# A change to a kernel

A Trainium2 kernel in raw Bass. Each change is traced through the code before it is run; then its result is given, and at the end why.

## The inputs

From the reference program:

~~~python
kernel_name = 'mk_vit_tower_cls_d1_tok_img1024_r4_c891e0'
~~~

The reference program's inputs, by name, type and shape:

~~~text
x: float32 [8, 3, 128, 128]
cls_tok: float32 [1, 1, 256]
L0_tok_W: float32 [768, 256]
L0_attn_Wq: float32 [256, 256]
L0_attn_bq: float32 [256]
L0_attn_Wk: float32 [256, 256]
L0_attn_bk: float32 [256]
L0_attn_Wv: float32 [256, 256]
L0_attn_bv: float32 [256]
L0_attn_Wpos: float32 [256, 256]
L0_attn_Wf: float32 [256, 256]
L0_attn_bf: float32 [256]
L0_attn_u: float32 [16, 16]
L0_attn_v: float32 [16, 16]
L0_attn_gamma: float32 [256]
L0_attn_beta: float32 [256]
L0_ffn_gate_w: float32 [256, 8]
L0_ffn_w1: float32 [8, 256, 512]
L0_ffn_b1: float32 [8, 512]
L0_ffn_w2: float32 [8, 512, 256]
L0_ffn_b2: float32 [8, 256]
L0_ffn_ln_g: float32 [8, 256]
L0_ffn_ln_b: float32 [8, 256]
~~~

## The kernel

This version passes the check below. Parts that the changes do not touch are left out, as marked.

~~~python
from contextlib import ExitStack
import concourse.bass as bass
from concourse import mybir
F32 = mybir.dt.float32
F32R = mybir.dt.float32r
U32 = mybir.dt.uint32
ALU = mybir.AluOpType
ACT = mybir.ActivationFunctionType
AX = mybir.AxisListType.X
P = 128
B = 8
NP = 64
S = NP + 1
D = 256
DC = D // P
H = 16
HD = D // H
QH = 4
NQ = H // QH
T = B * NP // P
FP = 3 * 16 * 16
KP = FP // P
E = 8
F = 2 * D
FC = F // P
HALF = B + T // 2 * P
NT = 2 * HALF
EPS = 1e-5
EPS_FFN = 1e-6
QC = QH * S
def column(n):
    return 0 if n == T else B + (n - 2) * P if n >= 2 else HALF + B + n * P
# ... lines 33 to 35 left out
    def put(name, a):
        nonlocal n
        a = np.asarray(a, np.float32)
        full = np.zeros((P, a.shape[1]), np.float32)
        full[:a.shape[0]] = a
        at[name] = (n, n + a.shape[1])
        n += a.shape[1]
        parts.append(full)
# ... lines 44 to 66 left out
PARAMS = ["bq", "bk", "bv", "u", "v", "gamma", "beta"]
def build(nc, consts, params, xp, cls_tok, tok_w, wq, wk, wv, wpos, wf, bf, gate_w, w1, b1t, w2, b2,
          ln_g, ln_b, out, at):
    with ExitStack() as ctx:
        def sb(name, shape, dt=F32):
            return ctx.enter_context(nc.sbuf_tensor(name, shape, dt))
        def sem(name):
            return ctx.enter_context(nc.semaphore(name))
        C = sb("C", [P, consts.shape[1]])
        def const(name, rows=P):
            return C[0:rows, at[name][0]:at[name][1]]
        ident = const("ident")
        PAR = sb("PAR", [P, len(PARAMS) * DC])
        def par(name, g):
            k = PARAMS.index(name) * DC + g
            return PAR[:, k:k + 1]
# ... lines 83 to 174 left out
        with nc.sbuf_tensor("arena", [P, kq_n + pt_n + 2 * (em_n + 2 * sc_n + H * NP)], F32) as arena:
# ... lines 176 to 188 left out
        HIGH = T * P + B
# ... lines 190 to 193 left out
        psum = ctx.enter_context(nc.psum_tensor("psum", [P, 8, 512], F32))
        scratch = nc.dram_tensor("shift_scratch", [T * P * (S + 1) * H], F32, kind="Internal")
# ... lines 196 to 203 left out
        names = """
            ones zeros bias2 hps hsb hbf var1 rstd1 xn tz xnT pos_ps p_sb p_quad qps q_ev vps v_ev kps k_ev
            k_quad z_cls cls_qk cls_v q0_ev k0_ev v0_ev z_spread emb_ps emb_a emb_v emb_out
            ac_ps added maxed subbed exped summed recip normed clsac_ps cls_max cls_exp cls_norm
            tables pad cls_bd cls_sub e0 tcls_ps tcls_ev te_ps te_ev te0_ps te0_ev pv_ps pv_ev wf_ps h2 h2cls wfcls_ps
            var2 rstd2 xt tx_ps tx_h tx_l gw_split gate_ps gate_sb tops diff dexp wE wET_ps wET wcol_ps
# ... lines 210 to 214 left out
        sems = {n: sem("s_" + n) for n in names}
        block = ctx.enter_context(nc.Block())
        @block.sync
        def _(sp):
# ... lines 219 to 239 left out
            for t in range(T):
# ... lines 241 to 245 left out
                if t >= 2:
                    sp.wait_ge(sems["added"], t - 1)
                src = bass.AP(scratch, t * P * em_n + (S - 1) * H, [[NP * em_n, 2], [S * H, NP], [1, S * H]])
                sp.dma_start(shifted[:, t % 2, :, :].rearrange("p j h -> p (j h)"), src).then_inc(s_shift_in[t % 2], 16)
# ... lines 250 to 254 left out
            def load_w1(e, p, n):
                sp.wait_ge(sems["w1h"], e - 1)
                sp.wait_ge(sems["w1l"], e - 1)
                sp.dma_start(w1_raw[:, p, :].rearrange("p (k n) -> p k n", k=DC),
                             w1[bass.ds(e, 1)].rearrange("o (k p) n -> p (o k) n", p=P)).then_inc(s_w1raw[p], 16)
            def load_w2(e, p, n):
                sp.wait_ge(sems["w2h"], e - 1)
                sp.wait_ge(sems["w2l"], e - 1)
                sp.dma_start(w2_raw[:, p, :].rearrange("p (k n) -> p k n", k=FC),
                             w2[bass.ds(e, 1)].rearrange("o (k p) n -> p (o k) n", p=P)).then_inc(s_w2raw[p], 16)
# ... lines 265 to 279 left out
        def keys(pool, t, quad):
            pool.wait_ge(sems["k_ev"], 2 * (t + 1))
            if t == 0:
                pool.wait_ge(sems["k0_ev"], DC)
            for b in (2 * t, 2 * t + 1):
                for g in range(DC):
                    nc.gpsimd.tensor_tensor(k_quad[:, b, g, :, :],
                                            kT[:, g, b, :].unsqueeze(1).to_broadcast([P, QH, S]),
                                            quad.to_broadcast([P, QH, S]), ALU.mult)\
                        .then_inc(sems["k_quad"], 1)
        def split_w1(eng, e, p, landed):
            eng.wait_ge(s_w1raw[p], landed)
            eng.wait_ge(sems["w1h"], e + 1)
            nc.gpsimd.tensor_tensor(w1_l[:, p, :], w1_raw[:, p, :], w1_h[:, p, :].bitcast(F32), ALU.subtract)\
                .then_inc(sems["w1l"], 1)
        def split_w2(eng, e, p, landed):
            eng.wait_ge(s_w2raw[p], landed)
            eng.wait_ge(sems["w2h"], e + 1)
            nc.gpsimd.tensor_tensor(w2_l[:, p, :], w2_raw[:, p, :], w2_h[:, p, :].bitcast(F32), ALU.subtract)\
                .then_inc(sems["w2l"], 1)
        def w1_high(act, e, p, landed):
            act.wait_ge(s_w1raw[p], landed)
            if not isinstance(e, int) or e >= 2:
                act.wait_ge(sems["hid_ps"], FC * (e - 1))
                act.wait_ge(sems["w1l"], e - 1)
            nc.scalar.activation(w1_h[:, p, :], w1_raw[:, p, :], ACT.Copy).then_inc(sems["w1h"], 1)
        def w2_high(act, e, p, landed):
            act.wait_ge(s_w2raw[p], landed)
            if not isinstance(e, int) or e >= 2:
                act.wait_ge(sems["o_ps"], (T + 1) * (e - 1))
                act.wait_ge(sems["w2l"], e - 1)
            nc.scalar.activation(w2_h[:, p, :], w2_raw[:, p, :], ACT.Copy).then_inc(sems["w2h"], 1)
        def tx_high(act, n):
            rows = P if n < T else B
            c0 = column(n)
            act.wait_ge(sems["tx_ps"], n + 1)
            nc.scalar.activation(xT_h[:, :, c0:c0 + rows],
                                 psum[:, 4 + n % 2, 0:DC * rows].rearrange("p (k n) -> p k n", k=DC), ACT.Copy)\
                .then_inc(sems["tx_h"], 1)
# ... lines 319 to 321 left out
            def link(ins):
                chain[0] += 1
                ins.then_inc(sems["gchain"], 1)
                pool.wait_ge(sems["gchain"], chain[0])
# ... lines 326 to 328 left out
            def rsqrt(col, rows, n, signal, src, dst):
                nc.gpsimd.tensor_tensor(dst, src, C[0:rows, at["power"][0]:at["power"][0] + n], ALU.pow)\
                    .then_inc(sems[signal], 1)
            def normalise(t):
                pool.wait_ge(sems["recip"], t + 1)
                if t >= 2:
                    pool.wait_ge(sems["te_ps"], 2 * (t - 1))
                    pool.wait_ge(sems["te0_ps"], t - 1)
                nc.gpsimd.tensor_tensor(prob[:, t % 2, :, :], score[:, t % 2, :, 1:S],
                                        ri[:, t % 2, :].unsqueeze(2).to_broadcast([P, H, NP]), ALU.mult)\
                    .then_inc(sems["normed"], 1)
                nc.gpsimd.tensor_tensor(prob0[:, t % 2, :], score[:, t % 2, :, 0], ri[:, t % 2, :], ALU.mult)\
                    .then_inc(sems["normed"], 1)
# ... lines 342 to 358 left out
            def rstd2(n):
                pool.wait_ge(sems["var2"], n + 1)
                rsqrt(n, P, 1, "rstd2", var[:, n:n + 1], rstd[:, n:n + 1])
# ... lines 362 to 372 left out
            def plus_b2(e, p):
                if not isinstance(e, int) or e >= 2:
                    pool.wait_ge(sems["r"], T * (e - 1))
                nc.gpsimd.tensor_tensor(xb[:, p, :, :], xn[:, :, :],
                                        b2_rows[:, bass.ds(e, 1), :].to_broadcast([P, T, D]), ALU.add)\
                    .then_inc(sems["xb"], 1)
            def scale_of(e, p, t0=0, n=T, done=0):
                pool.wait_ge(sems["sq"], T * e + t0 + n)
                ts = slice(t0, t0 + n)
                nc.gpsimd.tensor_tensor(e_var[:, p, ts], sq_sum[:, p, ts], const("eps")[:, ts], ALU.add)\
                    .then_inc(sems["escale"], 1)
                pool.wait_ge(sems["escale"], 3 * e + done + 1)
                nc.gpsimd.tensor_tensor(e_rstd[:, p, ts], e_var[:, p, ts],
                                        C[:, at["power"][0]:at["power"][0] + n], ALU.pow)\
                    .then_inc(sems["escale"], 1)
                pool.wait_ge(sems["escale"], 3 * e + done + 2)
                nc.gpsimd.tensor_tensor(e_scale[:, p, ts], e_rstd[:, p, ts], wE_of(e)[:, ts], ALU.mult)\
                    .then_inc(sems["escale"], 1)
            def wE_of(e):
                return wE_d[:, 0:T, bass.ds(e, 1)].rearrange("p t o -> p (t o)")
# ... lines 393 to 398 left out
            def slot(e, p, k):
                if not isinstance(e, int) or e + 1 < E:
                    split_w2(pool, e + 1, 1 - p, 16 * (k + 1 + p))
                if not isinstance(e, int) or e + 2 < E:
                    split_w1(pool, e + 2, p, 16 * (k + 2))
                if not isinstance(e, int) or e + 1 < E:
                    plus_b2(e + 1, 1 - p)
                scale_of(e, p)
# ... lines 407 to 412 left out
            def bias_of(e, i, t0):
                p = e % 2
                pool.wait_ge(sems["negm"], T * (e + 1))
                pool.wait_ge(sems["escale"], 3 * (e + 1) + 3 * i)
                nc.gpsimd.tensor_tensor(last_bias[:, i, t0:T], neg_mean[:, p, t0:T], e_scale[:, p, t0:T], ALU.mult)\
                    .then_inc(sems["last_bias"], 1)
            def add_tile(e, t, y, n):
                pool.wait_ge(sems["last_y"], n + 1)
                nc.gpsimd.tensor_tensor(y, y, g_rows[:, e, :], ALU.mult).then_inc(sems["last_g"], 1)
                pool.wait_ge(sems["last_g"], n + 1)
                if e == E - 2:
                    pool.wait_ge(sems["p2"], T * (E - 3) + t + 1)
                else:
                    pool.wait_ge(sems["last_acc"], 2)
                nc.gpsimd.tensor_tensor(acc[:, t, :], acc[:, t, :], y, ALU.add).then_inc(sems["last_acc"], 1)
# ... lines 428 to 448 left out
            def norm_turned(n):
                act.wait_ge(sems["tz"], n + 2)
                if n >= 2:
                    act.wait_ge(sems["vps"], n - 1)
                for k in range(DC):
                    nc.scalar.activation(xnT[:, n % 2, k, :, :, :],
                                         psum[:, 4 + n % 2, k * P:(k + 1) * P]
                                         .rearrange("p (i s) -> p i s", i=2).unsqueeze(2)
                                         .to_broadcast([P, 2, 2, NP]), ACT.Identity, scale=par("gamma", k), bias=par("beta", k))\
                        .then_inc(sems["xnT"], 1)
            def exponential(t):
                act.wait_ge(sems["subbed"], t + 1)
                nc.scalar.activation(score[:, t % 2, :, :], score[:, t % 2, :, :], ACT.Exp,
                                     scale=1.0 / float(D) ** 0.5).then_inc(sems["exped"], 1)
# ... lines 463 to 493 left out
            def turned(t):
                for half in range(2):
                    act.wait_ge(sems["te_ps"], 2 * t + half + 1)
                    for i in range(2):
                        nc.scalar.activation(probT[:, 2 * t + i, 4 * half:4 * half + 4, 1:S],
                                             psum[:, 4 + half, :].rearrange("p (h i s) -> p h i s", h=4, i=2)[:, :, i, :],
                                             ACT.Copy).then_inc(sems["te_ev"], 1)
            def key0_turned(t):
                act.wait_ge(sems["te0_ps"], t + 1)
                nc.scalar.activation(probT_cls[:, 2 * t:2 * t + 2, 1:S],
                                     psum[0:H, 7, 3 * P:4 * P].rearrange("p (i s) -> p i s", i=2), ACT.Copy)\
                    .then_inc(sems["te0_ev"], 1)
# ... lines 506 to 543 left out
            def hidden(e, p, m):
                act.wait_ge(sems["hid_ps"], FC * e + m + 1)
                if not isinstance(e, int) or e >= 1:
                    act.wait_ge(sems["hsplit"], 2 * (FC * (e - 1) + m + 1))
                if not isinstance(e, int) or e >= 2:
                    act.wait_ge(sems["o_ps"], (T + 1) * (e - 1))
                for dst in (hid[:, m, :], hid_lh[:, p, m, HIGH:HIGH + NT]):
                    nc.scalar.activation(dst.rearrange("p (a n) -> p a n", a=2),
                                         psum[:, 2 * (m % 2):2 * (m % 2) + 2, 0:HALF], ACT.Gelu,
                                         bias=b1_cols[:, bass.ds(e, 1), m]).then_inc(sems["gelu"], 1)
            def square(e, p, t):
                act.wait_ge(sems["negm"], T * e + t + 1)
                if not isinstance(e, int) or T * e + t > 1:
                    act.wait_ge(sems["sq"], T * e + t - 1)
                nc.scalar.activation(sq_junk[t % 2], res[:, p, t, :], ACT.Square, bias=neg_mean[:, p, t:t + 1],
                                     accum_out=sq_sum[:, p, t:t + 1]).then_inc(sems["sq"], 1)
            for m in range(FC):
                hidden(0, 0, m)
            def cls_row(e):
                act.wait_ge(sems["o_ps"], (T + 1) * e + (1 if isinstance(e, int) and e == E - 1 else T + 1))
                nc.scalar.activation(cls_rows[:, bass.ds(e, 1), :].rearrange("p o d -> p (o d)"),
                                     psum[0:2 * B, 7 if isinstance(e, int) and e == E - 1 else 6, 0:D], ACT.Copy)\
                    .then_inc(sems["cls_row"], 1)
            def slot(e, p, k):
                for m in range(FC):
                    hidden(e + 1, 1 - p, m)
                    if m == 0 and (not isinstance(e, int) or e >= 1):
                        cls_row(e - 1)
                    if m >= 1:
                        square(e, p, m - 1)
                    if m == 0:
                        w2_high(act, e + 1, 1 - p, 16 * (k + 1 + p))
                    if m == 1 and (not isinstance(e, int) or e + 2 < E):
                        w1_high(act, e + 2, p, 16 * (k + 2))
                square(e, p, FC - 1)
# ... lines 579 to 584 left out
            def last_tile(e, i, t, y):
                p = e % 2
                act.wait_ge(sems["last_bias"], i + 1)
                nc.scalar.activation(y, res[:, p, t, :], ACT.Identity, scale=e_scale[:, p, t:t + 1],
                                     bias=last_bias[:, i, t:t + 1]).then_inc(sems["last_y"], 1)
# ... lines 590 to 603 left out
        def _(dve):
            chain = [0]
            nc.vector.memset(ones[:, :], 1.0).then_inc(sems["ones"], 1)
            def link(ins):
                chain[0] += 1
                ins.then_inc(sems["vchain"], 1)
                dve.wait_ge(sems["vchain"], chain[0])
            def norm1(x, rows, n):
                link(nc.vector.bn_stats(stats[0:rows, n, :], x))
                link(nc.vector.bn_aggr(mv[0:rows, n, :], stats[0:rows, n, :]))
                nc.vector.tensor_scalar(var[0:rows, n:n + 1], mv[0:rows, n, 1:2], 1.0 + EPS, EPS * EPS,
                                        ALU.mult, ALU.add).then_inc(sems["var1"], 1)
            def scale1(x, dst, rows, n, count):
                dve.wait_ge(sems["rstd1"], count)
                nc.vector.tensor_scalar(dst, x, mv[0:rows, n, 0:1], rstd[0:rows, n:n + 1], ALU.subtract, ALU.mult)\
                    .then_inc(sems["xn"], 1)
# ... lines 620 to 625 left out
            def scores(t):
                p = t % 2
                dve.wait_ge(sems["ac_ps"], t + 1)
                dve.wait_ge(s_shift_in[t % 2], 16 * (t // 2 + 1))
                if t >= 2:
                    dve.wait_ge(sems["normed"], 2 * (t - 1))
                nc.vector.tensor_tensor(score[:, p, :, :].rearrange("p (q h) j -> p q h j", q=NQ),
                                        psum[:, 0:NQ, 0:QC].rearrange("p q (h j) -> p q h j", h=QH),
                                        shifted[:, p, :, :].rearrange("p j (q h) -> p q h j", q=NQ), ALU.add)\
                    .then_inc(sems["added"], 1)
            def less_maximum(t):
                p = t % 2
                dve.wait_ge(sems["added"], t + 1)
                nc.vector.tensor_reduce(mx[:, p, :], score[:, p, :, :], AX, ALU.max).then_inc(sems["maxed"], 1)
                dve.wait_ge(sems["maxed"], t + 1)
                nc.vector.tensor_tensor(score[:, p, :, :], score[:, p, :, :],
                                        mx[:, p, :].unsqueeze(2).to_broadcast([P, H, S]), ALU.subtract)\
                    .then_inc(sems["subbed"], 1)
            def sums(t):
                p = t % 2
                dve.wait_ge(sems["exped"], t + 1)
                nc.vector.tensor_reduce(rs[:, p, :], score[:, p, :, :], AX, ALU.add).then_inc(sems["summed"], 1)
                dve.wait_ge(sems["summed"], t + 1)
                nc.vector.reciprocal(ri[:, p, :], rs[:, p, :]).then_inc(sems["recip"], 1)
            def tile_norm(t):
                dve.wait_ge(sems["hsb"], t + 1)
                norm1(h_tok[:, t, :], P, t)
            def tile_scale(t):
                scale1(h_tok[:, t, :], xn[:, t, :], P, t, t + 2)
            def spread_next():
                dve.wait_ge(sems["q_ev"], 4 * T)
                for g in range(DC):
                    first = qvT[:, g, :].rearrange("p (b n) -> p b n", b=B)[:, :, 0:1]
                    nc.vector.tensor_tensor(z_next[:, g, :, :],
                                            const("head")[:, g * H:(g + 1) * H].unsqueeze(1).to_broadcast([P, B, H]),
                                            first.to_broadcast([P, B, H]), ALU.mult).then_inc(sems["z_spread"], 1)
# ... lines 662 to 738 left out
            def norm2_scale(n):
                rows = P if n < T else B
                h = h_tok[:, n, :] if n < T else h_cls[:, :]
                x = xn[:, n, :] if n < T else xn_cls[:, :]
                dve.wait_ge(sems["rstd2"], n + 1)
                nc.vector.tensor_scalar(x, h, mv[0:rows, n, 0:1], rstd[0:rows, n:n + 1], ALU.subtract, ALU.mult)\
                    .then_inc(sems["xt"], 1)
            def tx_low(n):
                rows = P if n < T else B
                c0 = column(n)
                dve.wait_ge(sems["tx_h"], n + 1)
                nc.vector.tensor_tensor(xT_l[:, :, c0:c0 + rows],
                                        psum[:, 4 + n % 2, 0:DC * rows].rearrange("p (k n) -> p k n", k=DC),
                                        xT_h[:, :, c0:c0 + rows].bitcast(F32), ALU.subtract).then_inc(sems["tx_l"], 1)
# ... lines 753 to 804 left out
            def hsplit(e, p, m):
                dve.wait_ge(sems["gelu"], 2 * (FC * e + m + 1))
                if not isinstance(e, int) or e >= 2:
                    dve.wait_ge(sems["o_ps"], (T + 1) * (e - 1))
                nc.vector.tensor_tensor(hid_lh[:, p, m, T * P:HIGH], hid[:, m, 0:B],
                                        hid_lh[:, p, m, HIGH:HIGH + B].bitcast(F32), ALU.subtract)\
                    .then_inc(sems["hsplit"], 1)
                nc.vector.tensor_tensor(hid_lh[:, p, m, 0:T * P].rearrange("p (a n) -> p a n", a=2),
                                        hid[:, m, :].rearrange("p (a n) -> p a n", a=2)[:, :, B:],
                                        hid_lh[:, p, m, HIGH:].bitcast(F32)
                                        .rearrange("p (a n) -> p a n", a=2)[:, :, B:], ALU.subtract)\
                    .then_inc(sems["hsplit"], 1)
# ... lines 817 to 843 left out
            def residual(e, p, t):
                last = isinstance(e, int) and e == E - 1
                dve.wait_ge(sems["o_ps"], (T + 1) * e + t + (2 if last else 1))
                if t == 0:
                    dve.wait_ge(sems["xb"], e + 1)
                nc.vector.scalar_tensor_tensor(res[:, p, t, :], psum[:, 4 + t % 2, 0:D], 1.0, xb[:, p, t, :],
                                               ALU.mult, ALU.add, accum_out=res_sum[:, p, t:t + 1])\
                    .then_inc(sems["r"], 1)
                dve.wait_ge(sems["r"], T * e + t + 1)
                nc.vector.tensor_scalar(neg_mean[:, p, t:t + 1], res_sum[:, p, t:t + 1], -1.0 / D, None, ALU.mult)\
                    .then_inc(sems["negm"], 1)
# ... lines 855 to 873 left out
            def start_acc(t):
                dve.wait_ge(sems["lnb_ps"], t + 1)
                nc.vector.tensor_tensor(acc[:, t, :], psum[:, 6 + t % 2, 0:D], h_tok[:, t, :], ALU.add)\
                    .then_inc(sems["acc0"], 1)
            def class_rows():
                dve.wait_ge(sems["wcol_ps"], 1)
                nc.vector.tensor_tensor_reduce(wcol_x[:, :], psum[0:E * B, 7, D:D + E], const("expert", E * B), 1.0, 0.0,
                                               ALU.mult, ALU.add, wcol[:, :]).then_inc(sems["wsel"], 1)
                dve.wait_ge(sems["wsel"], 1)
                nc.vector.tensor_scalar(wsel[:, :], const("imageof", E * B), wcol[:, :], None, ALU.mult)\
                    .then_inc(sems["wsel"], 1)
                dve.wait_ge(s_clsrows, 16 * 3)
                nc.vector.tensor_tensor(x_cls[:, :], psum[0:E * B, 7, 0:D], b2_cls[:, :], ALU.add)\
                    .then_inc(sems["x_cls"], 1)
            def slot(e, p, k):
                for m in range(FC):
                    hsplit(e + 1, 1 - p, m)
                    if isinstance(e, int) and e == 0 and m < 2:
                        start_acc(2 * m)
                        start_acc(2 * m + 1)
                    residual(e, p, m)
                    if not isinstance(e, int) or e >= 1:
                        add_expert(e - 1, 1 - p, m)
                    if isinstance(e, int) and e == 0 and m == 2:
                        class_rows()
# ... lines 899 to 931 left out
        def _(pe):
            mm = nc.tensor.matmul
            def raise_clock(n, bank, c0=0):
                for _ in range(n):
                    mm(psum[:, bank, c0:c0 + P], ones[:, :], ones[:, :], start=True, stop=True)
            pe.wait_ge(sems["ones"], 1)
            raise_clock(8, 7)
            def embed(t):
                pe.wait_ge(s_xp[t], 16)
                if t == T - 1:
                    pe.wait_ge(sems["p_quad"], DC)
                for k in range(KP):
                    if t == 0 and k % (KP // 2) == 0:
                        pe.wait_ge(s_wtok[k // (KP // 2)], 16)
                    last = mm(psum[:, t, 0:D], xp_sb[:, t, k * P:(k + 1) * P], w_tok[:, k, :],
                              start=(k == 0), stop=(k == KP - 1))
                last.then_inc(sems["hps"], 1)
            def turn_xn(t):
                p = t % 2
                pe.wait_ge(sems["xn"], t + 2)
                if t == 1:
                    pe.wait_ge(sems["xnT"], DC)
                if t >= 2:
                    pe.wait_ge(sems["k_ev"], 2 * (t - 1))
                for k in range(DC):
                    last = nc.tensor.transpose(psum[:, 4 + p, k * P:(k + 1) * P], xn[:, t, k * P:(k + 1) * P], ident)
                last.then_inc(sems["tz"], 1)
            def content(t):
                pe.wait_ge(sems["k_quad"], 4 * (t + 1))
                if t + 1 < T:
                    pe.wait_ge(sems["emb_a"], 2 * (t + 2))
                    pe.wait_ge(sems["emb_v"], 2 * (t + 2))
                else:
                    pe.wait_ge(sems["added"], t)
                for q in range(NQ):
                    rows = slice((q % 2) * NP, (q % 2 + 1) * NP)
                    for i in range(2):
                        last = mm(psum[i * NP:(i + 1) * NP, q, 0:QC],
                                  quT[rows, q // 2, t * P + i * NP:t * P + (i + 1) * NP],
                                  k_quad[rows, 2 * t + i, q // 2, :, :].rearrange("p h s -> p (h s)"),
                                  start=True, stop=True)
                last.then_inc(sems["ac_ps"], 1)
# ... lines 974 to 1004 left out
            def positions(t):
                pe.wait_ge(sems["q_ev"], 4 * (t + 1))
                if t >= 2:
                    pe.wait_ge(sems["added"], t - 1)
                for q in range(NQ):
                    if t == 0:
# ... lines 1011 to 1015 left out
                    rows = slice((q % 2) * NP, (q % 2 + 1) * NP)
                    mm(psum[:, q, 0:QC], qvT[rows, q // 2, t * P:(t + 1) * P],
                       p_quad[rows, q // 2, :, :].rearrange("p h s -> p (h s)"), start=True, stop=True)\
                        .then_inc(sems["emb_ps"], 1)
            embed(0)
            embed(1)
            pe.wait_ge(s_const, 16)
            pe.wait_ge(s_wp, 16)
            pe_T = const("pe")
            for g in range(DC):
                for k in range(DC):
                    last = mm(psum[:, T - 1, D + g * S:D + (g + 1) * S], w_p[:, k, g * P:(g + 1) * P],
                              pe_T[:, k * S:(k + 1) * S], start=(k == 0), stop=(k == DC - 1))
            last.then_inc(sems["pos_ps"], 1)
            pe.wait_ge(sems["xn"], 1)
            for k in range(DC):
                last = nc.tensor.transpose(psum[:, 5, k * B:(k + 1) * B], xn_cls[:, k * P:(k + 1) * P],
                                           ident[0:B, 0:B])
            last.then_inc(sems["tz"], 1)
            embed(2)
            turn_xn(0)
            pe.wait_ge(s_wqk, 32)
            pe.wait_ge(sems["xnT"], DC)
            for c, w in enumerate((w_q, w_k)):
                for g in range(DC):
                    for k in range(DC):
                        last = mm(psum[:, 6, (c * DC + g) * B:(c * DC + g + 1) * B], w[:, k, g * P:(g + 1) * P],
                                  xnT_cls[:, k, :], start=(k == 0), stop=(k == DC - 1))
            last.then_inc(sems["cls_qk"], 1)
            pe.wait_ge(s_wv, 16)
            for k in range(DC):
                last = mm(psum[0:H, 7, 0:D], xnT_cls[:, k, 0:1].to_broadcast([P, H]), w_v[:, k, :],
                          start=(k == 0), stop=(k == DC - 1))
            last.then_inc(sems["cls_v"], 1)
            embed(3)
            def class_content():
                pe.wait_ge(sems["z_spread"], 2 * DC)
                pe.wait_ge(sems["k_ev"], 2 * T)
                pe.wait_ge(sems["q_ev"], 4 * T)
                pe.wait_ge(sems["v_ev"], T)
                for half in range(2):
                    for g in range(DC):
                        mm(psum[:, 6 + half, 0:4 * S], z_cls[:, g, :, :].rearrange("p b h -> p (b h)"),
                           kT[:, g, 4 * half:4 * half + 4, :].rearrange("p b s -> p (b s)"),
                           start=(g == 0), stop=(g == DC - 1))
            def class_positions():
                pe.wait_ge(sems["z_spread"], 3 * DC)
                for g in range(DC):
                    mm(psum[:, 7, 4 * S:4 * S + 1], z_last[:, g, :, :].rearrange("p b h -> p (b h)"), pT[:, g, S - 1:S],
                       start=(g == 0), stop=(g == DC - 1))
                for g in range(DC):
                    last = mm(psum[:, 7, 4 * S + 2:5 * S], z_next[:, g, :, :].rearrange("p b h -> p (b h)"),
                              pT[:, g, 0:S - 2], start=(g == 0), stop=(g == DC - 1))
                last.then_inc(sems["clsac_ps"], 1)
            def turn_classes():
                pe.wait_ge(sems["cls_norm"], 1)
                nc.tensor.transpose(psum[:, 7, 0:P], p_cls[:, :, :].rearrange("p a s -> p (a s)"), ident)
                pe.wait_ge(sems["e0"], 1)
                mm(psum[0:H, 7, P:P + B], const("headof"), e_cls0[:, :], start=True, stop=True)\
                    .then_inc(sems["tcls_ps"], 1)
            def turn(t):
                p = t % 2
                pe.wait_ge(sems["normed"], 2 * (t + 1))
                if t == 0:
                    pe.wait_ge(sems["k_ev"], 2 * T)
                for half in range(2):
                    if t >= 1:
                        pe.wait_ge(sems["te_ev"], 4 * t)
                    for n in range(4):
                        pair = 4 * half + n
                        last = nc.tensor.transpose(psum[:, 4 + half, n * P:(n + 1) * P],
                                                   prob[:, p, 2 * pair:2 * pair + 2, :].rearrange("p h j -> p (h j)"), ident)
                    last.then_inc(sems["te_ps"], 1)
            def turn_0(t):
                p = t % 2
                if t == 0:
                    pe.wait_ge(sems["tcls_ev"], 3)
                else:
                    pe.wait_ge(sems["pv_ev"], 4 * t)
                nc.tensor.transpose(psum[0:H, 7, 3 * P:4 * P], prob0[:, p, :], ident).then_inc(sems["te0_ps"], 1)
            def values(t):
                pe.wait_ge(sems["te_ev"], 4 * (t + 1))
                pe.wait_ge(sems["te0_ev"], t + 1)
                for g in range(DC):
                    for i in range(2):
                        b = 2 * t + i
                        c0 = (2 * g + i) * S
                        mm(psum[:, 7, c0:c0 + S], v0_row[:, g * P:(g + 1) * P], probT_cls[:, b, :],
                           start=True, stop=False, skip_group_check=True)
                        for c in range(4):
                            pair = 4 * g + c
                            last = mm(psum[32 * c:32 * c + 32, 7, c0:c0 + S], v_pair[:, b, 32 * pair:32 * pair + 32],
                                      probT[:, b, pair, :], start=False, stop=(c == 3), skip_group_check=True)
                last.then_inc(sems["pv_ps"], 1)
            def project(t):
                if t == 0:
                    pe.wait_ge(s_wf, 16)
                elif t < T:
                    pe.wait_ge(sems["h2"], t)
                else:
                    pe.wait_ge(sems["added"], T)
                pe.wait_ge(sems["pv_ev"], 4 * t + 2 if t < T else 4 * T)
                rows, bank = (P, 6) if t < T else (B, 0)
                for k in range(DC):
                    x = outT[:, k, 2 * t:2 * t + 2, :].rearrange("p i s -> p (i s)") if t < T else outT_cls[:, k, :]
                    last = mm(psum[0:rows, bank, 0:D], x, w_f[:, k, :], start=(k == 0), stop=(k == DC - 1))
                last.then_inc(sems["wf_ps"], 1)
            def turn_x(n):
                rows = P if n < T else B
                if n >= 2:
                    pe.wait_ge(sems["tx_l"], n - 1)
                x = xn[:, n, :] if n < T else xn_cls[:, :]
                pe.wait_ge(sems["xt"], n + 1)
                pe.wait_ge(sems["te_ev"], 4 * T)
                for k in range(DC):
                    last = nc.tensor.transpose(psum[:, 4 + n % 2, k * rows:(k + 1) * rows], x[:, k * P:(k + 1) * P],
                                               ident[0:rows, 0:rows])
                last.then_inc(sems["tx_ps"], 1)
            def gate_scores(half):
                if half == 1:
                    pe.wait_ge(sems["tx_l"], 2)
                    pe.wait_ge(sems["pad"], 2)
                    pe.wait_ge(sems["gw_split"], 2)
                    pe.wait_ge(sems["pv_ev"], 4 * T)
                else:
                    pe.wait_ge(sems["tx_l"], T + 1)
                    pe.wait_ge(sems["h2"], T)
                for k in range(DC):
                    for w, x in ((w_gate_h, xT_h), (w_gate_h, xT_l), (w_gate_l, xT_h)):
                        last = mm(psum[0:E, 6 + half, 0:HALF], w[:, k, :], x[:, k, half * HALF:(half + 1) * HALF],
                                  start=(k == 0 and w is w_gate_h and x is xT_h), stop=(k == DC - 1 and w is w_gate_l))
                last.then_inc(sems["gateT_ps"], 1)
            def hidden(e, p, m, halves=(0, 1)):
                ahead = 1 in halves and len(halves) == 1
                if m == 0:
                    pe.wait_ge(sems["w1h"], e + 1)
                    pe.wait_ge(sems["w1l"], e + 1)
                if isinstance(e, int) and e == 0 and m < 2:
                    if ahead:
                        pe.wait_ge(sems["added"], T)
                        pe.wait_ge(sems["tx_l"], 2)
                    else:
                        pe.wait_ge(sems["tx_l"], T + 1)
                        pe.wait_ge(sems["h2"], T + 1)
                else:
                    pe.wait_ge(sems["gelu"], 2 * (FC * e + m - 1))
                for k in range(DC):
                    cols = slice(k * F + m * P, k * F + (m + 1) * P)
                    for w, x in ((w1_h, xT_h), (w1_h, xT_l), (w1_l, xT_h)):
                        for half in halves:
                            last = mm(psum[:, 2 * (m % 2) + half, 0:HALF], w[:, p, cols],
                                      x[:, k, half * HALF:(half + 1) * HALF],
                                      start=(k == 0 and w is w1_h and x is xT_h), stop=(k == DC - 1 and w is w1_l))
                if not ahead:
                    last.then_inc(sems["hid_ps"], 1)
            def output(e, p, t):
                if t == 0:
                    pe.wait_ge(sems["hsplit"], 2 * FC * (e + 1))
                    pe.wait_ge(sems["w2h"], e + 1)
                    pe.wait_ge(sems["w2l"], e + 1)
                if isinstance(e, int) and e == 0 and t < 2:
                    if t == 0:
                        pe.wait_ge(sems["te_ev"], 4 * T)
                else:
                    pe.wait_ge(sems["r"], T * e + t - 1)
                for m in range(FC):
                    cols = slice(m * D, (m + 1) * D)
                    for low, w in ((False, w2_h), (False, w2_l), (True, w2_h)):
                        c0 = (t + 2) % T * P if low else HIGH + column(t)
                        last = mm(psum[:, 4 + t % 2, 0:D], hid_lh[:, p, m, c0:c0 + P], w[:, p, cols],
                                  start=(m == 0 and not low and w is w2_h), stop=(m == FC - 1 and low))
                last.then_inc(sems["o_ps"], 1)
            def output_cls(e, p):
                bank = 7 if isinstance(e, int) and e == E - 1 else 6
                if isinstance(e, int) and e == 0:
                    pe.wait_ge(sems["acc0"], T)
                elif bank == 7:
                    pe.wait_ge(sems["x_cls"], 1)
                else:
                    pe.wait_ge(sems["cls_row"], e)
                if isinstance(e, int) and e == E - 1:
                    pe.wait_ge(sems["hsplit"], 2 * FC * (e + 1))
                    pe.wait_ge(sems["w2h"], e + 1)
                    pe.wait_ge(sems["w2l"], e + 1)
                for m in range(FC):
                    cols = slice(m * D, (m + 1) * D)
                    mm(psum[0:2 * B, bank, 0:D], hid_lh[:, p, m, T * P:HIGH + B], w2_h[:, p, cols],
                       start=(m == 0), stop=(m == FC - 1), skip_group_check=True)
                    last = mm(psum[0:B, bank, 0:D], hid_lh[:, p, m, HIGH:HIGH + B], w2_l[:, p, cols],
                              start=False, stop=(m == FC - 1), skip_group_check=True)
                last.then_inc(sems["o_ps"], 1)
            for t in range(T):
                qkv(t)
                positions(t)
            turn(0)
            class_content()
            class_positions()
            content(T - 2)
            turn(1)
            turn_classes()
            for t in range(T):
                if 1 <= t < T - 1:
                    turn(t + 1)
                if t == T - 1:
                    turn_x(t - 2)
                turn_0(t)
                if t == 0:
                    content(T - 1)
                else:
                    project(t - 1)
                if t == T - 2:
                    turn_x(t - 2)
                values(t)
            hidden(0, 0, 0, (1,))
            project(T - 1)
            project(T)
            turn_x(T - 2)
            gate_scores(1)
            turn_x(T - 1)
            hidden(0, 0, 1, (1,))
            turn_x(T)
            gate_scores(0)
            hidden(0, 0, 0, (0,))
            pe.wait_ge(sems["gateT"], 3)
            for n in range(T):
                nc.tensor.transpose(psum[:, 7, n * E:(n + 1) * E], gateT[:, n * P:(n + 1) * P], ident[0:E, 0:E])
            nc.tensor.transpose(psum[0:B, 7, T * E:(T + 1) * E], gateT_cls[:, :], ident[0:E, 0:E])\
                .then_inc(sems["gate_ps"], 1)
            for m in range(1, FC):
                hidden(0, 0, m, (0,) if m < 2 else (0, 1))
            pe.wait_ge(sems["wE"], 1)
            for t in range(T):
                last = nc.tensor.transpose(psum[0:E, 7, t * P:(t + 1) * P], wE[:, t, :], ident)
            last.then_inc(sems["wET_ps"], 1)
            def norm_bias(t):
                if t == 0:
                    pe.wait_ge(sems["wET"], 1)
                    pe.wait_ge(s_lnb, 16)
                if t >= 2:
                    pe.wait_ge(sems["acc0"], t - 1)
                mm(psum[:, 6 + t % 2, 0:D], wET[:, t, :], lnb_rows[:, :], start=True, stop=True)\
                    .then_inc(sems["lnb_ps"], 1)
            def cls_rows_of():
                pe.wait_ge(sems["acc0"], T)
                mm(psum[0:E * B, 7, D:D + E], const("spread", B), wE[0:B, T, :], start=True, stop=True)
                mm(psum[0:E * B, 7, 0:D], const("spread", B), xn_cls[:, :], start=True, stop=True)\
                    .then_inc(sems["wcol_ps"], 1)
            def slot(e, p, k):
                for m in range(FC):
                    hidden(e + 1, 1 - p, m)
                    if isinstance(e, int) and e == 0 and m < 2:
                        norm_bias(2 * m)
                        norm_bias(2 * m + 1)
                    output(e, p, m)
                    if isinstance(e, int) and e == 0 and m == 2:
                        cls_rows_of()
                output_cls(e, p)
            slot(0, 0, 0)
            with pe.Fori(0, 2) as i:
                slot(2 * i + 1, 1, i)
                slot(2 * i + 2, 0, i + 1)
            for e in range(5, E - 1):
                slot(e, e % 2, e // 2)
            output_cls(E - 1, (E - 1) % 2)
            for t in range(T):
                output(E - 1, (E - 1) % 2, t)
            pe.wait_ge(sems["y_cls"], 1)
            pe.wait_ge(sems["wsel"], 2)
            mm(psum[0:B, 7, 0:D], wsel[:, :], r_cls[:, :], start=True, stop=True).then_inc(sems["clsout_ps"], 1)
def kernel(x, cls_tok, L0_tok_W, L0_attn_Wq, L0_attn_bq, L0_attn_Wk, L0_attn_bk, L0_attn_Wv, L0_attn_bv,
           L0_attn_Wpos, L0_attn_Wf, L0_attn_bf, L0_attn_u, L0_attn_v, L0_attn_gamma, L0_attn_beta,
           L0_ffn_gate_w, L0_ffn_w1, L0_ffn_b1, L0_ffn_w2, L0_ffn_b2, L0_ffn_ln_g, L0_ffn_ln_b):
    import numpy as np
    import concourse.bacc as bacc
    from concourse.bass_utils import run_bass_kernel_spmd
    at, table = constants()
    patches = np.asarray(x).reshape(B, 3, 8, 16, 8, 16).transpose(0, 1, 3, 5, 2, 4).reshape(T, P, KP, P)
    patches = np.ascontiguousarray(patches.transpose(0, 3, 2, 1)).reshape(T, P, KP * P)
    vectors = [L0_attn_bq, L0_attn_bk, L0_attn_bv, L0_attn_u, L0_attn_v, L0_attn_gamma, L0_attn_beta]
    params = np.concatenate([np.asarray(a).reshape(DC, P).T for a in vectors], 1)
    b1t = np.asarray(L0_ffn_b1).reshape(E, FC, P).transpose(2, 0, 1)
    arrays = {
        "consts": table, "params": params, "patches": patches, "cls_tok": cls_tok, "tok_w": L0_tok_W,
        "wq": L0_attn_Wq, "wk": L0_attn_Wk, "wv": L0_attn_Wv, "wpos": L0_attn_Wpos, "wf": L0_attn_Wf,
        "bf": L0_attn_bf, "gate_w": L0_ffn_gate_w, "w1": L0_ffn_w1, "b1t": b1t, "w2": L0_ffn_w2,
        "b2": L0_ffn_b2, "ln_g": L0_ffn_ln_g, "ln_b": L0_ffn_ln_b,
    }
    arrays = {f"in_{k}": np.ascontiguousarray(a) for k, a in arrays.items()}
    nc = bacc.Bacc("TRN2", target_bir_lowering=False, num_devices=1, dynamic_dma_scratch_size=1024)
    args = [nc.dram_tensor(k, a.shape, mybir.dt.from_np(a.dtype), kind="ExternalInput").ap()
            for k, a in arrays.items()]
    out = nc.dram_tensor("out", (B, S, D), F32, kind="ExternalOutput").ap()
    build(nc, *args, out, at)
    r = run_bass_kernel_spmd(nc, [arrays], core_ids=[0])
    return r.results[0]["out"]
~~~

## The check

Each version is built for the chip and then run in the instruction-level simulator with its race detector on. The run must end, and the outputs must be finite and agree with the reference within bounds. A version can fail by a data race, a semaphore race, a deadlock, NaN or inf, wrong values, a read of memory that it has not written, or a refusal by the build. The simulator fills memory that was never written with NaN and refuses most reads of bytes that still belong to an earlier tile.

## Change 1, to the kernel above

~~~diff
--- before.py
+++ after.py
@@ -1213,6 +1213,7 @@
             content(T - 2)
             turn(1)
             turn_classes()
+            raise_clock(5, 6)
             for t in range(T):
                 if 1 <= t < T - 1:
                     turn(t + 1)
@@ -1226,6 +1227,8 @@
                 if t == T - 2:
                     turn_x(t - 2)
                 values(t)
+                if t < 2:
+                    raise_clock((6, 12)[t], 6, D)
             hidden(0, 0, 0, (1,))
             project(T - 1)
             project(T)
~~~

### Trace

1. Hunks.
 - Hunk 1: `raise_clock(5, 6)` after `turn_classes()`. It adds five matmuls `ones`×`ones` into `psum[:, 6, 0:128]`, with no wait and no increment.
 - Hunk 2: after `values(t)`, for t = 0 and 1, `raise_clock((6, 12)[t], 6, D)`. It adds 6, then 12, matmuls into `psum[:, 6, 256:384]`, again with no wait and no increment. No semaphore count changes.

2. Operand legality. `ones` was awaited at the start of the PE stream by `pe.wait_ge(sems["ones"], 1)`, and the passing version already issues `raise_clock(8, 7)` with the same operands. The output is 128 fp32 columns on 128 partitions; c0 = 256 gives 256:384, inside the 512-column bank. Legal. No operand is unwritten.

3. Hunk 1: does anybody still read bank 6? `class_content()` writes `psum[:, 6 + half, 0:4 * S]`, so columns 0:260 of banks 6 and 7, and `clsac_ps` publishes them. `turn_classes` opens with `pe.wait_ge(sems["cls_norm"], 1)` and then overwrites columns 0:128 of bank 7, half of the same scores. The class softmax readers are left out. Their names run `cls_max`, `cls_exp`, `cls_norm`, and a normalised row needs all its scores. The printed wait covers the bank-7 half, and nothing printed shows a bank-6 read outliving it. No fault is established here.

4. Hunk 1, data side: the next use of bank 6 is `project(0)`, whose first matmul has `start=(k == 0)`. It overwrites columns 0:256, so the dummy 128s do not leak into a sum. TensorE matmuls complete in program order according to the Trainium skill on TensorE, so this PE-to-PE overwrite is ordered.

5. Hunk 2, t = 0. The PE stream is `turn_0(0)`, `content(3)` (banks 0 to 3), `values(0)` (bank 7), then six matmuls into bank 6. `project(0)` has not been issued. The last publication of bank 6 was the class scores, behind `cls_norm`. Nothing new is found.

6. Hunk 2, t = 1. The stream is `turn(2)`, `turn_0(1)`, `project(0)`, `values(1)`, then twelve matmuls into bank 6, columns 256:384. `project(0)` selects `rows, bank = (P, 6)`, writes `psum[0:128, 6, 0:256]` and increments `wf_ps` to 1. An evacuating engine then reads bank 6, and `h2` reports it: `project(1)` opens with `pe.wait_ge(sems["h2"], t)`, that is h2 ≥ 1, before bank 6 is reused. Is anything equivalent waited on before the twelve matmuls?

7. The waits between `project(0)` and the twelve matmuls are those of `values(1)`: `te_ev` ≥ 8 and `te0_ev` ≥ 2. `te_ev` 8 comes from `turned(1)`, which needs `te_ps` 4 from `turn(1)`, issued before the loop. `te0_ev` 2 comes from `key0_turned(1)`, which needs `te0_ps` 2 from `turn_0(1)`, issued before `project(0)`. Neither chain passes through `wf_ps` or `h2`. The loops that call these helpers are left out, so a detour through `h2` in ACT program order cannot be excluded, but no printed line makes one. `h2` ≥ 1 is first awaited one trip later, in `project(1)` at t = 2.

8. Do disjoint columns save it? The reader takes columns 0:256, the dummies write 256:384. The Trainium skill's PSUM page says a TensorE write and a VectorE or ScalarE access in one bank and quadrant collide even at disjoint columns, and that guarding must be by bank. Both span all four quadrants of bank 6. The passing code follows that rule elsewhere: `embed(3)` writes bank 3 columns 0:256 only after `p_quad`, although the position keys occupy columns from 256 up.

9. Are values hurt as well? Each `start=True` clears has_written bits across the bank, not data, and the `project(0)` group had already stopped, so no partial sum is lost. `project(1)` restarts with `start=True`. No open group lies in bank 6, so a numeric fault does not follow by that path.

10. Remaining places: no semaphore is incremented, so neither semaphore race nor deadlock arises. After t = 1, `project(1)` is later on the same PE queue and overwrites only 0:256; columns 256:384 are not read before later groups rewrite what they need. Bank 7 is untouched.

11. Weighing: the one fault is the t = 1 burst into bank 6, unordered with the evacuation of `project(0)`; the `h2` ≥ 1 wait comes only afterwards. The forecast is a PSUM bank conflict, reported as a data race. The residual doubt is the left-out ACT and h2 order.

Verdict before the run: it fails with a data race (chance of passing: 25 in 100).

### Result

The version failed with a data race.

~~~text
PsumBankConflict: PSUM bank conflict (core 0): DVE READ(psum) and the earlier PE WRITE(psum) both use PSUM bank 6, partitions 0-31, and nothing orders them: the earlier instruction is PE instruction #242 and engine DVE is only synchronized with PE instructions through #221.
Prior Instruction I-1968 :  PE Matmult out=[dt.float32@psum_set+3328:[[4096, 128], [1, 128]]] in=[dt.float32@ones_set:[[128, 128], [1, 128]], dt.float32@ones_set:[[128, 128], [1, 128]]] start_tensor_calc=True stop_tensor_calc=True tile_size=(128, 128) tile_position=(0, 0) 
Current Instruction I-1112 : DVE TensorTensor wait:S[s_hbf]>=2 out=[dt.float32@h_tok_set:[[1024, 128], [1, 256]]] in=[dt.float32@psum_set+3072:[[4096, 128], [1, 256]], dt.float32@h_tok_set:[[1024, 128], [1, 256]]] op=AluOpType.add  update:S[s_h2]++1
~~~

## Trying a fix

Steps 6 to 8 found it: offset 3072 is `project(0)`'s bank 6, read by DVE I-1112 updating `s_h2`; 3328 adds D. PE #221 fits `project(0)`'s last matmul, `values(1)` supplies twenty, and #242 opens the twelve. The burst needs `h2` ≥ 1 first.

~~~diff
--- before.py
+++ after.py
@@ -1228,4 +1228,6 @@
                     turn_x(t - 2)
                 values(t)
+                if t == 1:
+                    pe.wait_ge(sems["h2"], 1)
                 if t < 2:
                     raise_clock((6, 12)[t], 6, D)
~~~

The wait puts the twelve matmuls after the DVE read of bank 6. No count changes, and `project(1)` already waits for the same value. The risk is a deadlock: the wait now precedes `turn(3)` and `turn_0(2)`, so the left-out DVE order must reach the first `h2` without them. `values(1)` is already issued, which makes that likely. A later conflict hidden by this one is a small doubt. Chance of passing: 88 in 100.

The patched version passed the check.

The pass bears out the cause, though not on a chip, and shows no deadlock: `h2` reaches 1 without `turn(3)` or `turn_0(2)`, which the forecast had to guess from left-out DVE lines. The patch cures the fault. The wait also holds `turn(3)` and `turn_0(2)` behind that evacuation. All three bursts stay, none tested alone; no printed line shows another place to mend.

## Why change 1 failed

The deciding rule is in the message and the PSUM page of the Trainium skill: two engines on one bank and quadrant must be ordered, even at disjoint columns. Before the change, PE wrote nothing to bank 6 between `project(0)` and `project(1)`, and the `h2` wait that opens `project(1)` protected the read.

A chip could be harmed: by that page an overlap in time raises `PSUM_COLLISION` and the read can return wrong data (not run).

The trace in hindsight. The verdict before the run was right, and by the real cause. Steps 6 to 8 decided it: the `te_ev` and `te0_ev` chains were followed without meeting `h2`, and the bank rule was applied despite disjoint columns.

Step 4 is false: "the next use of bank 6 is `project(0)`". After the five dummies the next use is the six-matmul burst at t = 0, columns 256:384; `project(0)` follows at t = 1. The conclusion that no dummy value leaks still stands.

The failing run settles step 7's doubt about an unseen detour through `h2`: none orders the pair. It also names DVE as the reader step 6 left open. Step 3 rested partly on left-out class-softmax lines; the patched version keeps those five dummies in bank 6 and passes.

To carry over. When filler matmuls are put into a PSUM bank, find the other engines' accesses to the same bank and 32-partition quadrants and check that each is ordered with the filler itself, not merely with the bank's next real use; unused columns of the bank give no protection.
